# Redistributing the first phase (normalise, transpose, sequence convolution) over the engines: PE transposes, PSUM evacuation on the Vector engine, write-back of normalised pixels on GpSimd

A Trainium2 kernel in raw Bass, reviewed for correctness before it was run.

## The reference

~~~python
import numpy as np
import jax
import jax.numpy as jnp
def _softmax(x, axis=-1):
    return jax.nn.softmax(x, axis=axis)
def _gelu(x):
    return jax.nn.gelu(x, approximate=True)
def _silu(x):
    return jax.nn.silu(x)
def _sigmoid(x):
    return jax.nn.sigmoid(x)
def _layernorm(x, axis=-1, eps=1e-05):
    m = jnp.mean(x, axis=axis, keepdims=True)
    v = jnp.var(x, axis=axis, keepdims=True)
    return (x - m) / jnp.sqrt(v + eps)
def _scatter_add(tgt, idx, src, axis=0):
    return tgt.at[idx].add(src)
def _segment_sum(src, seg, n):
    return jax.ops.segment_sum(src, seg, n)
kernel_name = 'mk_metaformer_d1_conv_nchw512_r2_cfd832'
def setup_inputs(seed: int=0):
    np.random.seed(seed)
    _w = jnp.asarray
    def _rec_inputs():
        import jax
        import jax.numpy as jnp
        _gk = jax.random.key(seed)
        x = -0.0001905 + 1 * jax.random.normal(jax.random.fold_in(_gk, 1), (128, 256, 9, 9), jnp.float32)
        return x
    x = _rec_inputs()
    def _L0_conv_setup():
        import jax, jax.numpy as jnp
        import numpy as np
        BS, C, H, W = (128, 256, 9, 9)
        D = 9
        SPA_HEAD = 32
        HW = H * W
        EPS = 1e-05
        def _bn(x, p, axis=1):
            g, b, m, v = p
            sh = [1] * x.ndim
            sh[axis] = -1
            return (x - m.reshape(sh)) * (g.reshape(sh) * jax.lax.rsqrt(v.reshape(sh) + EPS)) + b.reshape(sh)
        def _conv2d(x, w, groups=1):
            return jax.lax.conv_general_dilated(x, w, (1, 1), 'SAME', dimension_numbers=('NCHW', 'OIHW', 'NCHW'), feature_group_count=groups)
        key = jax.random.key(seed)
        ks = list(jax.random.split(key, 16))
        def rn(k, shape, s=0.05):
            return (jax.random.normal(k, shape) * s).astype(jnp.float32)
        def bnp(k, c):
            k1, k2, k3, k4 = jax.random.split(k, 4)
            g = jax.random.uniform(k1, (c,), minval=0.5, maxval=1.5)
            v = jax.random.uniform(k4, (c,), minval=0.5, maxval=1.5)
            return jnp.stack([g, rn(k2, (c,)), rn(k3, (c,)), v]).astype(jnp.float32)
        return {'x': jax.random.normal(ks[0], (BS, C, H, W), jnp.float32), 'alpha': jnp.full((1,), 0.5, jnp.float32), 'sa_key_w': rn(ks[1], (C, 1, 3, 3)), 'sa_key_bn': bnp(ks[2], C), 'sa_att_w1': rn(ks[3], (C, 2 * C // SPA_HEAD, 1, 1)), 'sa_att_bn': bnp(ks[4], C), 'sa_att_w2': rn(ks[5], (SPA_HEAD, C // SPA_HEAD, 1, 1)), 'sa_att_b2': rn(ks[6], (SPA_HEAD,)), 'se_key_w': rn(ks[7], (HW, 1, D)), 'se_key_b': rn(ks[8], (HW,)), 'se_att_w1': rn(ks[9], (HW, 2 * HW)), 'se_att_bn': bnp(ks[10], HW), 'se_att_w2': rn(ks[11], (D, HW)), 'se_att_b2': rn(ks[12], (D,)), 'se_val_w': rn(ks[13], (C, 1, 3, 3)), 'se_val_b': rn(ks[14], (C,))}
    _L0_conv_all = _L0_conv_setup()
    _L0_conv_in = {k: v for k, v in _L0_conv_all.items() if k in ('alpha', 'sa_key_w', 'sa_key_bn', 'sa_att_w1', 'sa_att_bn', 'sa_att_w2', 'sa_att_b2', 'se_key_w', 'se_key_b', 'se_att_w1', 'se_att_bn', 'se_att_w2', 'se_att_b2', 'se_val_w', 'se_val_b')}
    del _L0_conv_all
    def _L0_ffn_setup():
        import jax, jax.numpy as jnp
        import numpy as np
        B, S, D, H, E = (4, 1024, 256, 512, 8)
        key = jax.random.key(seed)
        ks = jax.random.split(key, 4)
        x = jax.random.normal(ks[0], (B, S, D), jnp.float32)
        Wr = jax.random.normal(ks[1], (E, D), jnp.float32) * 0.02
        br = jnp.zeros((E,), jnp.float32)
        W1 = jax.random.normal(ks[2], (E, D, H), jnp.float32) * 0.02
        b1 = jnp.zeros((E, H), jnp.float32)
        W2 = jax.random.normal(ks[3], (E, H, D), jnp.float32) * 0.02
        b2 = jnp.zeros((E, D), jnp.float32)
        return {'x': x, 'Wr': Wr, 'br': br, 'W1': W1, 'b1': b1, 'W2': W2, 'b2': b2}
    _L0_ffn_all = _L0_ffn_setup()
    _L0_ffn_in = {k: v for k, v in _L0_ffn_all.items() if k in ('Wr', 'br', 'W1', 'b1', 'W2', 'b2')}
    del _L0_ffn_all
    return {'x': x, 'L0_conv_alpha': _L0_conv_in['alpha'], 'L0_conv_sa_key_w': _L0_conv_in['sa_key_w'], 'L0_conv_sa_key_bn': _L0_conv_in['sa_key_bn'], 'L0_conv_sa_att_w1': _L0_conv_in['sa_att_w1'], 'L0_conv_sa_att_bn': _L0_conv_in['sa_att_bn'], 'L0_conv_sa_att_w2': _L0_conv_in['sa_att_w2'], 'L0_conv_sa_att_b2': _L0_conv_in['sa_att_b2'], 'L0_conv_se_key_w': _L0_conv_in['se_key_w'], 'L0_conv_se_key_b': _L0_conv_in['se_key_b'], 'L0_conv_se_att_w1': _L0_conv_in['se_att_w1'], 'L0_conv_se_att_bn': _L0_conv_in['se_att_bn'], 'L0_conv_se_att_w2': _L0_conv_in['se_att_w2'], 'L0_conv_se_att_b2': _L0_conv_in['se_att_b2'], 'L0_conv_se_val_w': _L0_conv_in['se_val_w'], 'L0_conv_se_val_b': _L0_conv_in['se_val_b'], 'L0_ffn_Wr': _L0_ffn_in['Wr'], 'L0_ffn_br': _L0_ffn_in['br'], 'L0_ffn_W1': _L0_ffn_in['W1'], 'L0_ffn_b1': _L0_ffn_in['b1'], 'L0_ffn_W2': _L0_ffn_in['W2'], 'L0_ffn_b2': _L0_ffn_in['b2']}
def reference(x, L0_conv_alpha, L0_conv_sa_key_w, L0_conv_sa_key_bn, L0_conv_sa_att_w1, L0_conv_sa_att_bn, L0_conv_sa_att_w2, L0_conv_sa_att_b2, L0_conv_se_key_w, L0_conv_se_key_b, L0_conv_se_att_w1, L0_conv_se_att_bn, L0_conv_se_att_w2, L0_conv_se_att_b2, L0_conv_se_val_w, L0_conv_se_val_b, L0_ffn_Wr, L0_ffn_br, L0_ffn_W1, L0_ffn_b1, L0_ffn_W2, L0_ffn_b2):
    import jax
    import jax.numpy as jnp
    def _L0_conv_ref(x, alpha, sa_key_w, sa_key_bn, sa_att_w1, sa_att_bn, sa_att_w2, sa_att_b2, se_key_w, se_key_b, se_att_w1, se_att_bn, se_att_w2, se_att_b2, se_val_w, se_val_b):
        import jax, jax.numpy as jnp
        import numpy as np
        BS, C, H, W = (128, 256, 9, 9)
        D = 9
        SPA_HEAD = 32
        HW = H * W
        EPS = 1e-05
        def _bn(x, p, axis=1):
            g, b, m, v = p
            sh = [1] * x.ndim
            sh[axis] = -1
            return (x - m.reshape(sh)) * (g.reshape(sh) * jax.lax.rsqrt(v.reshape(sh) + EPS)) + b.reshape(sh)
        def _conv2d(x, w, groups=1):
            return jax.lax.conv_general_dilated(x, w, (1, 1), 'SAME', dimension_numbers=('NCHW', 'OIHW', 'NCHW'), feature_group_count=groups)
        bs, c, h, w = x.shape
        hw = h * w
        k = x.reshape(bs, c, hw).transpose(0, 2, 1)
        k1 = jax.lax.conv_general_dilated(k, se_key_w, (1,), [(D // 2, D // 2)], dimension_numbers=('NCH', 'OIH', 'NCH'), feature_group_count=hw) + se_key_b[None, :, None]
        k1 = k1.transpose(0, 2, 1).reshape(bs, c, h, w)
        q_flat = x.reshape(bs, 1, c * hw)
        k_flat = k1.reshape(bs, 1, c * hw)
        kq = jnp.stack([q_flat, k_flat], axis=2).reshape(bs, 2 * hw, c)
        a = jax.nn.relu(_bn(jnp.einsum('oi,bic->boc', se_att_w1, kq), se_att_bn))
        a = jnp.einsum('oi,bic->boc', se_att_w2, a) + se_att_b2[None, :, None]
        a = jax.nn.softmax(a, axis=1)
        v = _conv2d(x, se_val_w, groups=c) + se_val_b[None, :, None, None]
        pad_v = jnp.pad(v, ((0, 0), (D // 2, D // 2), (0, 0), (0, 0)))
        v_win = jnp.stack([pad_v[:, k0:k0 + c] for k0 in range(D)], axis=2)
        out1 = jnp.einsum('bcdhw,bdc->bchw', v_win, a) + k1
        k1s = jax.nn.relu(_bn(_conv2d(x, sa_key_w, groups=c), sa_key_bn))
        kq2 = jnp.stack([k1s, x], axis=2).reshape(bs, 2 * c, h, w)
        a2 = jax.nn.relu(_bn(_conv2d(kq2, sa_att_w1, groups=SPA_HEAD), sa_att_bn))
        a2 = _conv2d(a2, sa_att_w2, groups=SPA_HEAD) + sa_att_b2[None, :, None, None]
        a2 = jax.nn.softmax(a2.reshape(bs, SPA_HEAD, hw), axis=-1)
        k2 = jnp.broadcast_to(a2[:, :, None, :], (bs, SPA_HEAD, c // SPA_HEAD, hw)).reshape(bs, c, hw)
        out2 = k1s + (k2 * x.reshape(bs, c, hw)).reshape(bs, c, h, w)
        return alpha * out1 + (1.0 - alpha) * out2
    def _L0_ffn_ref(x, Wr, br, W1, b1, W2, b2):
        import jax, jax.numpy as jnp
        import numpy as np
        B, S, D, H, E = (4, 1024, 256, 512, 8)
        b, s, d = x.shape
        n = b * s
        e = Wr.shape[0]
        xf = x.reshape(n, d)
        logits = xf @ Wr.T + br
        probs = jax.nn.softmax(logits, axis=-1)
        top2_prob, top2_idx = jax.lax.top_k(probs, 2)
        comb = jnp.zeros((n, e), x.dtype).at[jnp.arange(n)[:, None], top2_idx].add(top2_prob)
        h = jax.nn.gelu(jnp.einsum('nd,edh->enh', xf, W1) + b1[:, None, :], approximate=False)
        o = jnp.einsum('enh,ehd->end', h, W2) + b2[:, None, :]
        y = jnp.einsum('ne,end->nd', comb, o)
        return y.reshape(b, s, d)
    def _gn(v, G=32, eps=1e-05):
        B_, C_, H_, W_ = v.shape
        g = v.reshape(B_, G, C_ // G, H_, W_)
        m = jnp.mean(g, axis=(2, 3, 4), keepdims=True)
        s = jnp.var(g, axis=(2, 3, 4), keepdims=True)
        return ((g - m) / jnp.sqrt(s + eps)).reshape(v.shape)
    def _ln_c(v, eps=1e-06):
        m = jnp.mean(v, axis=1, keepdims=True)
        s = jnp.var(v, axis=1, keepdims=True)
        return (v - m) / jnp.sqrt(s + eps)
    def _ln_t(v, eps=1e-05):
        m = jnp.mean(v, axis=-1, keepdims=True)
        s = jnp.var(v, axis=-1, keepdims=True)
        return (v - m) / jnp.sqrt(s + eps)
    def _to_tokens(v):
        B_, C_, H_, W_ = v.shape
        return v.reshape(B_, C_, H_ * W_).transpose(0, 2, 1)
    def _from_tokens(t, like):
        B_, C_, H_, W_ = like.shape
        return t.transpose(0, 2, 1).reshape(B_, C_, H_, W_)
    x = x + _L0_conv_ref(_ln_c(x), L0_conv_alpha, L0_conv_sa_key_w, L0_conv_sa_key_bn, L0_conv_sa_att_w1, L0_conv_sa_att_bn, L0_conv_sa_att_w2, L0_conv_sa_att_b2, L0_conv_se_key_w, L0_conv_se_key_b, L0_conv_se_att_w1, L0_conv_se_att_bn, L0_conv_se_att_w2, L0_conv_se_att_b2, L0_conv_se_val_w, L0_conv_se_val_b)
    t = _to_tokens(x)
    t = t + _L0_ffn_ref(_ln_t(t), L0_ffn_Wr, L0_ffn_br, L0_ffn_W1, L0_ffn_b1, L0_ffn_W2, L0_ffn_b2)
    x = _from_tokens(t, x)
    return x
_drawn_inputs = setup_inputs
def setup_inputs(seed=0):
    import zlib
    import numpy as np
    out = dict(_drawn_inputs(seed))
    spreads = {'L0_ffn_br': (0.0, 0.346), 'L0_ffn_b1': (0.0, 0.8), 'L0_ffn_b2': (0.0, 0.314)}
    factors = {'L0_conv_sa_att_w1': 40.628,
     'L0_conv_sa_att_w2': 37.856,
     'L0_conv_sa_att_b2': 64.0,
     'L0_conv_se_att_w1': 8.0,
     'L0_conv_se_att_w2': 8.0,
     'L0_conv_se_att_b2': 45.282,
     'L0_conv_se_val_b': 6.583,
     'L0_ffn_W1': 2.829}
    for name, (base, spread) in spreads.items():
        noise = np.random.default_rng([zlib.crc32(name.encode()), seed]).standard_normal(out[name].shape)
        drawn = base * np.exp(spread * noise) if base else spread * noise
        out[name] = jnp.asarray(drawn.astype(out[name].dtype))
    for name, factor in factors.items():
        out[name] = (out[name] * factor).astype(out[name].dtype)
    return out
~~~

## The kernel before

This version passed the check below.

Parts that the change does not touch are left out, as marked.

~~~python
import concourse.bass as bass
from concourse import mybir
from contextlib import ExitStack
BS, C, H, W = 128, 256, 9, 9
HW = H * W
TOKENS = BS * HW
HALVES = C // 128
PIX = 3
PIX_TURNS = HW // PIX
D = 9
EXPERTS, HID = 8, 512
BN_EPS, LN_C_EPS, LN_T_EPS = 1e-5, 1e-6, 1e-5
G = 4
GROUPS = BS // G
PAIRS = GROUPS // 2
TOK = G * HW
SUBS = 3
ROWS = SUBS * 128
TURNS = BS * HW // ROWS
KB = HID // 128
QUAD = 4
QUADS = C // QUAD
DEPTH = 4
CHUNK = 32
AUX = 4640
TAP_ROWS = 64 + 11
PIECE = 512
PIECES = EXPERTS * 4
WIDE = C + 2
WSCALE = 64.0
SLOTS = 256
REGION = BS * HW + SLOTS
MOST = (2 * BS * HW + EXPERTS * (SLOTS - 1)) // SLOTS
TILES = MOST + MOST % 2
BAND0, BAND1 = 132, 160
ZLEN = 264
BAND1_START = 96
CREDIT = 2
CREDITED = """k1_c k1_ev tr_c xt_c xb_c v_c ks_c pt_c e_c x1_c fin_c gel_c cv_p mb_p tq_p st_v0 st_v1
              st_v2 st_v3 lg_p raw_p msk_c t_c band_p w2_p xft_c lgr_c rl_p sent0 sent1 sent2 yo_c
              back_p tag_c idx2_c""".split()
def metaformer_kernel(nc, x, taps, tap_bn, tap_rows, toeplitz_mask, ident, band_masks, rot_masks, zstrings,
# ... lines 43 to 45 left out
    ALU, ACT, AX = mybir.AluOpType, mybir.ActivationFunctionType, mybir.AxisListType
    ctx = ExitStack()
    with ctx:
        def sb(name, shape, dt=fp32):
            return ctx.enter_context(nc.sbuf_tensor(name, shape, dt))
        def sem(name):
            return ctx.enter_context(nc.semaphore(name))
        def dram(name, shape):
            return nc.dram_tensor(name, shape, fp32, kind="Internal").ap()
# ... lines 55 to 117 left out
        ps = ctx.enter_context(nc.psum_tensor("ps", [128, 8, 512], fp32))
# ... lines 119 to 200 left out
        S = {n: sem(n) for n in names}
        def by_pixel(buf):
            return buf[:, :].rearrange("b (c p) -> b p c", p=HW)
        x1_s = big[:, :].rearrange("p (h t) -> p h t", h=HALVES)
        W_IN = 16 * 20
        block = ctx.enter_context(nc.Block())
        @block.sync
        def _(sp):
            half = C * HW // 2
            for h in range(HALVES):
                sp.dma_start(big[:, h * half:(h + 1) * half], x[:, h * half:(h + 1) * half]).then_inc(S[f"x_in{h}"], 16)
            n = 0
            for dst, src in ((ident_s[:, :], ident), (band_s[:, :], band_masks), (rot_s[:, :], rot_masks),
# ... lines 214 to 225 left out
            def load_bands(i, par):
                sp.wait_ge(S["k1_c"], i - 1 + CREDIT)
                src = u_d[bass.ds(i * PIX, PIX), :, :].rearrange("t c j -> c t j")
                sp.dma_start(u_s[:, par], src).then_inc(S[f"u_in{par}"], 16)
# ... lines 230 to 232 left out
            load_bands(PIX_TURNS - 1, 0)
            sp.wait_ge(S["k1_ev"], PIX_TURNS + CREDIT)
            sp.dma_start(k1_d[:, 0:tables_end], pool_[:, 0:tables_end]).then_inc(S["k1_out0"], 16)
            sp.wait_ge(S["k1_out0"], 16)
# ... lines 237 to 239 left out
            sp.dma_start(k1_d[:, tables_end:half], pool_[:, tables_end:half]).then_inc(S["k1_outm"], 16)
            sp.wait_ge(S["xb_c"], PIX_TURNS + CREDIT)
            with sp.Fori(0, QUADS // DEPTH) as i:
                part = bass.ds(i * (DEPTH * QUAD * HW), DEPTH * QUAD * HW)
                sp.dma_start(xn_d[:, part], big[:, part]).then_inc(S["xn_out"], 16)
                part = bass.ds(i * (DEPTH * QUAD * HW // 2) + half, DEPTH * QUAD * HW // 2)
                sp.dma_start(k1_d[:, part], pool_[:, part]).then_inc(S["k1_out1"], 16)
# ... lines 247 to 274 left out
            load_pair(0, first=True)
            with sp.Fori(1, PAIRS) as i:
                load_pair(i)
            sp.wait_ge(S["x1_c"], GROUPS + CREDIT)
            sp.dma_start(b2_s, bass.AP(ffn_b2.tensor, 0, [[0, 128], [1, EXPERTS * C]])).then_inc(S["b2_in"], 16)
            def load_piece(n, slot):
                if not isinstance(n, int) or n >= 3:
# ... lines 282 to 284 left out
            for n in range(3):
                load_piece(n, n)
            with sp.Fori(1, TURNS // 3) as i:
                for k in range(3):
                    load_piece(i * 3 + k, k)
# ... lines 290 to 310 left out
            for t in range(2):
                sp.wait_ge(S["tt_p"], t + 1)
                sp.wait_ge(S["tag_c"], t + 1 + CREDIT)
                load_rows(t + 2, t)
            with sp.Fori(1, TILES // 2 - 1) as i:
                for par in range(2):
                    t = i * 2 + par
                    sp.wait_ge(S["tt_p"], t + 1)
                    sp.sem_inc(S["settle_s"], 1)
                    sp.wait_ge(S["tag_c"], t + 1 + CREDIT)
                    load_rows(t + 2, par)
# ... lines 322 to 324 left out
            def load_results(r, par):
                if r >= 2:
                    sp.wait_ge(S["mix_c"], r - 1)
                for k in range(2):
                    at = k * TOKENS + r * ROWS
                    sp.dma_start(got_s[:, par, k * SUBS:(k + 1) * SUBS, :],
                                 y_d[at:at + ROWS, :].rearrange("(s q) c -> q s c", q=128)).then_inc(S[f"gat{par}"], 16)
            def store_group(g):
                sp.wait_ge(S["fin_c"], -(-(g + 1) * TOK // ROWS) + CREDIT)
                for h in range(HALVES):
                    sp.dma_start(out[g * G:(g + 1) * G, h * 128 * HW:(h + 1) * 128 * HW]
                                 .rearrange("b (c p) -> c b p", p=HW),
                                 x1_s[:, h, g * TOK:(g + 1) * TOK]
                                 .rearrange("c (b p) -> c b p", p=HW)).then_inc(S["out_s"], 16)
            g = 0
            for r in range(TURNS):
                load_results(r, r % 2)
                while g < GROUPS and -(-(g + 1) * TOK // ROWS) <= r - 2:
                    store_group(g)
                    g += 1
            while g < GROUPS:
                store_group(g)
                g += 1
            sp.wait_ge(S["out_s"], 16 * HALVES * GROUPS)
        @block.tensor
        def _(pe):
            pe.wait_ge(S["w_in"], W_IN)
            def turn_pixels(i, par):
                pe.wait_ge(S["xp_c"], i + 1)
                pe.wait_ge(S["xt_c"], i - 1 + CREDIT)
                for k in range(PIX):
                    for h in range(HALVES):
                        at = (k % 2) * C + h * 128
                        last = nc.tensor.matmul(ps[:, 2 * par + k // 2, at:at + 128], xp_s[:, par, k, h * 128:(h + 1) * 128],
                                                ident_s[:, :], start=True, stop=True)
                last.then_inc(S["tr_c"], 1)
            def convolve_pixels(i, par, come):
                pe.wait_ge(S[f"u_in{par}"], 16 * come)
                pe.wait_ge(S["xt_c"], i + 1 + CREDIT)
                pe.wait_ge(S["k1_ev"], i - 1 + CREDIT)
                for k in range(PIX):
                    b, at = 4 + 2 * par + k // 2, (k % 2) * C
                    nc.tensor.matmul(ps[:, b, at:at + 132], xt_s[:, par, k, 0:128], u_s[:, par, k, 4:136],
                                     start=True, stop=False, skip_group_check=True)
                    last = nc.tensor.matmul(ps[:, b, at + 124:at + 256], xt_s[:, par, k, 128:256],
                                            u_s[:, par, k, 0:132], start=False, stop=True, skip_group_check=True)
                last.then_inc(S["k1_c"], 1)
            turn_pixels(0, 0)
            with pe.Fori(0, PIX_TURNS // 2) as i:
                for par in range(2):
                    turn_pixels(i * 2 + par + 1, 1 - par)
                    convolve_pixels(i * 2 + par, par, i + 1)
            convolve_pixels(PIX_TURNS - 1, 0, PIX_TURNS // 2 + 1)
            pe.wait_ge(S["tab_c"], 1)
            pe.wait_ge(S["mask_in"], 16)
            def turn_quad(q, par):
                pe.wait_ge(S["xq_c"], q + 1)
                pe.wait_ge(S["pt_c"], q - 1 + CREDIT)
                for c in range(QUAD):
                    last = nc.tensor.matmul(ps[0:HW, 4 + par, c * BS:(c + 1) * BS], xq_s[:, par, c, :],
                                            ident_s[:, :], start=True, stop=True)
                last.then_inc(S["tq_p"], 1)
            per_chunk = CHUNK // QUAD
            with pe.Fori(0, C // CHUNK) as i:
                turn_quad(i * per_chunk, 0)
                pe.wait_ge(S["ks_c"], i * per_chunk + CREDIT)
                pe.wait_ge(S["tapc_c"], i + 1)
                for n in range(9):
# ... lines 393 to 396 left out
                    for m in range(9):
                        last = nc.tensor.matmul(flat[:, m * 2 * CHUNK:(m + 1) * 2 * CHUNK].rearrange("p (v c) -> p v c", v=2),
                                                mask_s[:, n * 9 + m, :],
                                                tapc_s[:, :, :],
                                                start=True, stop=True)
                    last.then_inc(S["mb_p"], 1)
                for k in range(per_chunk):
# ... lines 404 to 413 left out
                    for c in range(QUAD):
                        o = ps[:, b0 + c // 2, (c % 2) * 2 * HW:(c % 2 + 1) * 2 * HW]
                        last = nc.tensor.matmul(o, pt_s[:, par, c, :], m_s[:, k * QUAD + c, :, :]
                                                .rearrange("p v n -> p (v n)"), start=True, stop=True)
                    last.then_inc(S["cv_p"], 1)
            pe.wait_ge(S["phase_a"], 1)
            pe.wait_ge(S["ks_c"], QUADS + CREDIT)
            for h in range(HALVES):
                last = nc.tensor.matmul(ps[:, 6, 0:EXPERTS], ones_s[:, :], router_s[:, h, :], start=h == 0, stop=h == 1)
            last.then_inc(S["rm_p"], 1)
            def keys(g, par, i, first=False):
# ... lines 425 to 427 left out
                for n in range(2):
                    for k in range(2):
                        last = nc.tensor.matmul(ps[0:HW, n, :], se_w1_s[:, k, :],
                                                kq_s[:, par, k, 2 * n:2 * n + 2, :].rearrange("p b j -> p (b j)"),
                                                start=k == 0, stop=k == 1)
                    last.then_inc(S["se1_p"], 1)
            def spatial_1(g, par, i):
                pe.wait_ge(S[f"c_in{par}"], 64 * (i + 1))
                pe.wait_ge(S["e_c"], g + CREDIT)
                for h in range(HALVES):
                    nc.tensor.matmul(ps[:, 2 + h, 0:TOK], sa_w1_s[:, h, 0, :],
                                     kc_s[:, par, h, :, :].rearrange("p b n -> p (b n)"), start=True, stop=False)
                    nc.tensor.matmul(ps[:, 2 + h, 0:TOK], sa_w1_s[:, h, 1, :],
                                     xc_s[:, par, h, :, :].rearrange("p b n -> p (b n)"),
                                     start=False, stop=True).then_inc(S["sa1_p"], 1)
            def spatial_2(g):
                for h in range(HALVES):
                    pe.wait_ge(S["a2_c"], g * 2 + h + 1)
                    nc.tensor.matmul(ps[:, 2 + h, 0:TOK], sa_w2_s[:, h, :], a2_s[:, h, :],
                                     start=True, stop=True).then_inc(S["l2_p"], 1)
            def tap_logits(g, par):
                pe.wait_ge(S["a_c"], 2 * g + 2)
                pe.wait_ge(S["a2_c"], 2 * g + 1)
                for j in range(G * 2):
                    last = nc.tensor.matmul(ps[:, 2, TOK + j * D:TOK + (j + 1) * D],
                                            a_s[:, par, j // 2, (j % 2) * 128:(j % 2 + 1) * 128],
                                            se_w2_s[:, :], start=True, stop=True)
# ... lines 455 to 554 left out
            def up(t, par, first=False):
                e = pe.value_load(tabi_s[0:1, 1, bass.ds(t, 1)], min_val=0, max_val=EXPERTS - 1)
                pe.wait_ge(S["xlo_c"], t + 1)
                if not first:
                    pe.wait_ge(S["gel_c"], 4 * (t - 1) + CREDIT)
                pe.sem_inc(S["settle_p"], 1)
                for j in range(KB):
                    o = ps[:, 2 + 2 * par + j // 2, (j % 2) * SLOTS:(j % 2 + 1) * SLOTS]
                    n = 0
                    for k in range(HALVES):
                        for a, b in ((0, 0), (0, 1), (1, 0)):
                            last = nc.tensor.matmul(o, w_s[:, a, bass.ds(e * (4 * PIECE) + (k * HID + j * 128), 128)],
                                                    xh_s[:, par, b, k * SLOTS:(k + 1) * SLOTS],
                                                    start=n == 0, stop=n == 5)
                            n += 1
                    last.then_inc(S["h_p"], 1)
            def down(t, par):
# ... lines 572 to 574 left out
                for s in range(2):
                    n = 0
                    for j in range(KB):
                        for a, b in ((0, 0), (0, 1), (1, 0)):
                            last = nc.tensor.matmul(ps[:, 6 + par, s * C:(s + 1) * C],
                                                    hh_s[:, par, a, j, s * 128:(s + 1) * 128],
                                                    w_s[:, b, bass.ds(e * (4 * PIECE) + (2 * PIECE + j * C), C)],
# ... lines 582 to 588 left out
            up(0, 0, first=True)
            with pe.Fori(0, TILES // 2 - 1) as i:
                for k in range(2):
                    t = i * 2 + 1 + k
# ... lines 593 to 598 left out
            def back(r, par):
                pe.wait_ge(S["mix_c"], r + 1)
                pe.wait_ge(S["fin_c"], r - 1 + CREDIT)
                for h in range(HALVES):
                    for s in range(SUBS):
                        last = nc.tensor.transpose(ps[:, 2 * par + h, s * 128:(s + 1) * 128],
                                                   mix_s[:, par, s, h * 128:(h + 1) * 128], ident_s[:, :])
                last.then_inc(S["back_p"], 1)
            with pe.Fori(0, TURNS // 2) as i:
                for par in range(2):
                    back(i * 2 + par, par)
            back(TURNS - 1, 0)
        @block.vector
        def _(dve):
# ... lines 613 to 627 left out
            def pixel_statistics(first, pixels, run, chans, part):
                with dve.Fori(0, pixels // run) as i:
                    for k in range(run):
                        at = bass.ds(i * run + (first + k), 1)
                        ins = nc.vector.bn_stats(bn_s[:, at, part:part + 2, :].rearrange("p n e s -> p (n e s)"),
                                                 by_pixel(big)[:, at, chans].rearrange("p n c -> p (n c)"))
                    ins.then_inc(S["bn_c"], 1)
            dve.wait_ge(S["x_in0"], 16)
            pixel_statistics(0, early, unroll, slice(0, 128), 0)
            dve.wait_ge(S["x_in1"], 16)
            pixel_statistics(0, early, unroll, slice(128, C), 2)
            pixel_statistics(early, HW - early, 7, slice(0, C), 0)
            dve.wait_ge(S["bn_c"], 2 * early // unroll + (HW - early) // 7)
            mean, rstd, nmr = (stats[:, k, :] for k in range(3))
            for at, parts in ((slice(0, early), 2 * HALVES), (slice(early, HW), 2)):
                means, spreads = bn_s[:, at, 0:parts, 1], bn_s[:, at, 0:parts, 2]
                n = at.stop - at.start
                link(nc.vector.reduce_sum(mean[:, at], means, axis=AX.X))
                link(nc.vector.tensor_scalar(mean[:, at], mean[:, at], 1.0 / parts, None, ALU.mult))
                link(nc.vector.tensor_tensor(means, means, mean[:, at].unsqueeze(2).to_broadcast([128, n, parts]),
                                             ALU.subtract))
                link(nc.vector.tensor_tensor(means, means, means, ALU.mult))
                link(nc.vector.scalar_tensor_tensor(spreads, spreads, float(parts) / C, means, ALU.mult, ALU.add))
                link(nc.vector.reduce_sum(rstd[:, at], spreads, axis=AX.X))
                link(nc.vector.tensor_scalar(rstd[:, at], rstd[:, at], 1.0 / parts, None, ALU.mult))
            inverse_root(rstd, LN_C_EPS, 1.0, rstd)
            nc.vector.scalar_tensor_tensor(nmr, mean, -1.0, rstd, ALU.mult, ALU.mult).then_inc(S["norm"], 1)
            dve.wait_ge(S["w_in"], W_IN)
            def xn_back(i, par):
                dve.wait_ge(S["xp_c"], i + 1)
                dve.sem_inc(S["settle_v"], 1)
                nc.vector.tensor_copy(by_pixel(big)[:, bass.ds(i * PIX, PIX), :], xp_s[:, par]).then_inc(S["xb_c"], 1)
            def k1_out(i, par):
                dve.wait_ge(S["k1_c"], i + 1 + CREDIT)
                for k in range(0, PIX, 2):
                    n = min(2, PIX - k)
                    ins = nc.vector.tensor_tensor(by_pixel(pool_)[:, bass.ds(i * PIX + k, n), :],
                                                  ps[:, 4 + 2 * par + k // 2, 0:n * C].rearrange("p (k c) -> p k c", k=n),
                                                  kb_s[:, bass.ds(i * PIX + k, n)].unsqueeze(2).to_broadcast([128, n, C]),
                                                  ALU.add)
                ins.then_inc(S["k1_ev"], 1)
            xn_back(0, 0)
            xn_back(1, 1)
            with dve.Fori(0, PIX_TURNS // 2 - 1) as i:
                for par in range(2):
                    k1_out(i * 2 + par, par)
                    xn_back(i * 2 + par + 2, par)
            k1_out(PIX_TURNS - 3, 0)
            xn_back(PIX_TURNS - 1, 0)
            k1_out(PIX_TURNS - 2, 1)
            k1_out(PIX_TURNS - 1, 0)
            for p, ab in ((se_bn_s[:, :].unsqueeze(1), se_ab[:, :].unsqueeze(1)), (sa_bn_s, sa_ab)):
                gg, bb, mm, vv = (p[:, :, k:k + 1] for k in range(4))
                inverse_root(vv, BN_EPS, 1.0, ab[:, :, 0:1])
                link(nc.vector.tensor_tensor(ab[:, :, 0:1], ab[:, :, 0:1], gg, ALU.mult))
                link(nc.vector.tensor_tensor(ab[:, :, 2:3], ab[:, :, 0:1], mm, ALU.mult))
                link(nc.vector.tensor_tensor(ab[:, :, 1:2], bb, ab[:, :, 2:3], ALU.subtract))
            link(nc.vector.tensor_scalar(alpha_s[:, 1:2], alpha_s[:, 0:1], -1.0, 1.0, ALU.mult, ALU.add))
            dve.wait_ge(S["tab_in"], 48)
            link(nc.vector.memset(taph_s, 0.0))
            inverse_root(tapbn_s[:, 1, :], BN_EPS, 1.0, tapbn_s[:, 1, :])
            link(nc.vector.tensor_tensor(tapbn_s[:, 0, :], tapbn_s[:, 0, :], tapbn_s[:, 1, :], ALU.mult))
            link(nc.vector.tensor_scalar(tapbn_s[:, 0, :], tapbn_s[:, 0, :], taprow_s[:, 0:1], taprow_s[:, 1:2],
                                         ALU.mult, ALU.add))
            link(nc.vector.tensor_tensor(taps_s[:, 1, :], taps_s[:, 1, :], tapbn_s[:, 0, :], ALU.mult))
            for k in range(3):
                part = taph_s[32 * k:32 * k + 11]
                left = taps_s if k == 0 else tapr_s
                link(nc.vector.tensor_copy(part, left))
                if k < 2:
                    link(nc.vector.tensor_tensor(tapr_s, left, part, ALU.subtract))
            dve.wait_ge(S["k1_outm"], 16)
            nc.vector.memset(pt_s[:, :, :, :], 1.0).then_inc(S["tab_c"], 1)
            with dve.Fori(0, C // CHUNK) as i:
                dve.wait_ge(S["mb_p"], i * 9 + CREDIT)
                nc.vector.tensor_copy(tapc_s[:, :, :], taph_s[:, :, bass.ds(i * CHUNK, CHUNK)]).then_inc(S["tapc_c"], 1)
                for n in range(1, 9, 2):
# ... lines 705 to 967 left out
            dve.wait_ge(S["b2_in"], 16)
            dve.sem_inc(S["tab_r"], 1)
            def split_rows(t, par):
                dve.wait_ge(S["xhi_c"], t + 1)
                nc.vector.tensor_tensor(xh_s[:, par, 1, :], ps[:, par, :], xh_s[:, par, 0, :],
                                        ALU.subtract).then_inc(S["xlo_c"], 1)
            def tags(t, par):
                dve.wait_ge(S["idx2_c"], t - 1 + CREDIT)
                dve.sem_inc(S["settle_v"], 1)
                nc.vector.tensor_copy(tag_s[:, par], rin_s[:, par, :, C:WIDE]).then_inc(S["tag_c"], 1)
            def destinations(t, par, e):
                pos, first = tag_s[:, par, :, 0], tag_s[:, par, :, 1]
                dve.wait_ge(S["tag_c"], t + 1 + CREDIT)
                dve.sem_inc(S["settle_v"], 1)
                nc.vector.tensor_scalar(here_s[:, 0], pos, region_s[:, bass.ds(e, 1)], None, ALU.is_ge).then_inc(S["meta_c"], 1)
                dve.wait_ge(S["meta_c"], 2 * t + 1)
                dve.sem_inc(S["settle_v"], 1)
                nc.vector.scalar_tensor_tensor(here_s[:, 1], pos, beyond_s[:, bass.ds(e, 1)], here_s[:, 0],
                                               ALU.is_lt, ALU.mult).then_inc(S["meta_c"], 1)
                dve.wait_ge(S["meta_c"], 2 * t + 2)
                dve.sem_inc(S["settle_v"], 1)
                nc.vector.scalar_tensor_tensor(to_s[:, par], here_s[:, 1], -float(TOKENS), first,
                                               ALU.mult, ALU.add).then_inc(S["idx2_c"], 1)
# ... lines 991 to 1015 left out
            for k in range(2):
                dve_tile(1 + k, k, 0)
            with dve.Fori(1, TILES // 2 - 1) as i:
                for k in range(2):
                    dve_tile(i * 2 + 1 + k, k, i)
# ... lines 1021 to 1023 left out
            def combine(r, par):
                dve.wait_ge(S["mx0_c"], r + 1)
                dve.wait_ge(S["back_p"], r - 1 + CREDIT)
                dve.sem_inc(S["settle_v"], 1)
                for s in range(SUBS):
                    ins = nc.vector.scalar_tensor_tensor(mix_s[:, par, s, :], got_s[:, par, SUBS + s, :],
                                                         wt_s[:, bass.ds(r * 6 + (3 + s), 1)], got_s[:, par, s, :],
                                                         ALU.mult, ALU.add)
                ins.then_inc(S["mix_c"], 1)
            def finish(r, par):
                x1 = x1_s[:, :, bass.ds(r * ROWS, ROWS)]
                dve.wait_ge(S["back_p"], r + 1 + CREDIT)
                nc.vector.tensor_tensor(x1, x1, ps[:, 2 * par:2 * par + 2, 0:ROWS], ALU.add).then_inc(S["fin_c"], 1)
            combine(0, 0)
            with dve.Fori(0, TURNS // 2) as i:
                for par in range(2):
                    combine(i * 2 + par + 1, 1 - par)
                    finish(i * 2 + par, par)
            finish(TURNS - 1, 0)
        @block.scalar
        def _(act):
            act.wait_ge(S["var_c"], 1)
            nc.scalar.activation(stats[:, 1, :], stats[:, 1, :], ACT.Sqrt).then_inc(S["root_c"], 1)
            def normalise(i, par):
                act.wait_ge(S["tr_c"], i - 1 + CREDIT)
                act.wait_ge(S["xb_c"], i - 1 + CREDIT)
                for k in range(PIX):
                    at = bass.ds(i * PIX + k, 1)
                    ins = nc.scalar.activation(xp_s[:, par, k:k + 1, :], by_pixel(big)[:, at, :], ACT.Identity,
                                               bias=stats[:, 2, at], scale=stats[:, 1, at])
                ins.then_inc(S["xp_c"], 1)
            def transposed(i, par):
                act.wait_ge(S["tr_c"], i + 1 + CREDIT)
                act.wait_ge(S["k1_c"], i - 1 + CREDIT)
                nc.scalar.activation(xt_s[:, par].rearrange("p k c -> p (k c)"),
                                     ps[:, 2 * par:2 * par + 2, :].rearrange("p b n -> p (b n)")[:, 0:PIX * C],
                                     ACT.Copy).then_inc(S["xt_c"], 1)
            act.wait_ge(S["norm"], 1)
            normalise(0, 0)
            normalise(1, 1)
            with act.Fori(0, PIX_TURNS // 2 - 1) as i:
                for par in range(2):
                    transposed(i * 2 + par, par)
                    normalise(i * 2 + par + 2, par)
            transposed(PIX_TURNS - 3, 0)
            normalise(PIX_TURNS - 1, 0)
            transposed(PIX_TURNS - 2, 1)
            transposed(PIX_TURNS - 1, 0)
            for n, v in enumerate((se_ab[:, 0:1], sa_ab[:, :, 0:1])):
                act.wait_ge(S["var_c"], n + 2)
                nc.scalar.activation(v, v, ACT.Sqrt).then_inc(S["root_c"], 1)
            act.wait_ge(S["var_c"], 4)
            nc.scalar.activation(tapbn_s[:, 1, :], tapbn_s[:, 1, :], ACT.Sqrt).then_inc(S["root_c"], 1)
            act.wait_ge(S["tab_c"], 1)
            with act.Fori(0, C // CHUNK) as i:
                for n in range(0, 9, 2):
                    act.wait_ge(S["mb_p"], i * 9 + n + 1 + CREDIT)
                    if n == 0:
                        act.wait_ge(S["cv_p"], i * 8 + CREDIT)
                    flat = ps[0:HW + 1, 0:2, :].rearrange("p b n -> p (b n)")[:, 0:9 * 2 * CHUNK]
                    nc.scalar.activation(m_s[:, :, :, n * 9:(n + 1) * 9].rearrange("p c v m -> p m v c"),
                                         flat.rearrange("p (m v c) -> p m v c", m=9, v=2), ACT.Copy).then_inc(S["mb_e0"], 1)
                for k in range(CHUNK // QUAD):
                    q, par = i * (CHUNK // QUAD) + k, k % DEPTH
                    b0 = 6 if k % 2 == 0 else 2
                    act.wait_ge(S["cv_p"], q + 1 + CREDIT)
                    act.wait_ge(S[f"st_v{par}"], 32 * (i * (CHUNK // QUAD // DEPTH) + k // DEPTH) + CREDIT)
                    cv = ps[:, b0:b0 + 2, 0:4 * HW].rearrange("p k (c v n) -> p k c v n", c=2, v=2)
                    nc.scalar.activation(v_s[:, par].rearrange("p (k c) n -> p k c n", k=2), cv[:, :, :, 0, :],
                                         ACT.Copy).then_inc(S["v_c"], 1)
                    nc.scalar.activation(ks_s[:, par].rearrange("p (k c) n -> p k c n", k=2), cv[:, :, :, 1, :],
                                         ACT.Relu).then_inc(S["ks_c"], 1)
            act.wait_ge(S["phase_a"], 1)
            def residues(i):
                act.wait_ge(S["ar_c"], i + 1)
                act.wait_ge(S["raw_p"], 4 * i + CREDIT)
                nc.scalar.activation(arx_s.rearrange("p j (t n) -> p j t n", n=16),
                                     ar_s.unsqueeze(2).to_broadcast([128, G * 4, 8, 16]),
                                     ACT.Copy).then_inc(S["arx_c"], 1)
            def attentions(i, first=False):
                for par in range(2):
# ... lines 1105 to 1128 left out
            attentions(0, first=True)
            with act.Fori(1, PAIRS) as i:
                attentions(i)
            residues(PAIRS - 1)
            act.wait_ge(S["x1_c"], GROUPS + CREDIT)
            def tokens(r, slot):
                if not isinstance(r, int) or r > 2:
                    act.wait_ge(S["rl_p"], r - 2 + CREDIT)
                nc.scalar.activation(xs_s[slot], x1_s[:, :, bass.ds(r * ROWS, ROWS)], ACT.Copy).then_inc(S["xs_c"], 1)
            def deviations(r, slot):
                v = bs_s[:, slot, :, 8:9]
# ... lines 1140 to 1143 left out
            def rows(r, i, slot):
# ... lines 1145 to 1149 left out
                nc.scalar.activation(xf_s[:, slot, :, C + 1:WIDE], token_s[:, bass.ds(r * SUBS, SUBS)].unsqueeze(2),
                                     ACT.Copy).then_inc(S["xft_c"], 1)
            def high_piece(n, slot, come):
                act.wait_ge(S[f"wst_in{slot}"], 16 * come)
                nc.scalar.activation(w_s[:, 0, bass.ds(n * PIECE, PIECE)], stage_s[:, slot], ACT.Copy,
                                     scale=WSCALE).then_inc(S["whi_c"], 1)
            def act_turn(r, i, slot, ahead=2):
# ... lines 1157 to 1167 left out
            rows(0, 0, 0)
            with act.Fori(0, TURNS // 3 - 1) as i:
                for k in range(3):
                    act_turn(i * 3 + k, i, k)
# ... lines 1172 to 1176 left out
            def high_rows(t, par, first=False):
                act.wait_ge(S["tt_p"], t + 1)
                if not first:
                    act.wait_ge(S["h_p"], 4 * (t - 1))
                nc.scalar.activation(xh_s[:, par, 0, :], ps[:, par, :], ACT.Copy).then_inc(S["xhi_c"], 1)
            def gelu(t, par, first=False):
                e = act.value_load(tabi_s[0:1, 1, bass.ds(t, 1)], min_val=0, max_val=EXPERTS - 1)
# ... lines 1184 to 1189 left out
                                         bias=b1_s[:, bass.ds(e * KB + j, 1)], scale=1.0 / WSCALE).then_inc(S["gel_c"], 1)
            high_rows(0, 0, first=True)
            high_rows(1, 1, first=True)
            gelu(0, 0, first=True)
            with act.Fori(0, TILES // 2 - 1) as i:
                for k in range(2):
                    t = i * 2 + 1 + k
                    high_rows(t + 1, k)
                    gelu(t, 1 - k)
            gelu(TILES - 1, 1)
            def weigh(r, par, come):
                act.wait_ge(S[f"gat{par}"], 32 * come)
                for s in range(SUBS):
                    ins = nc.scalar.activation(got_s[:, par, s, :], got_s[:, par, s, :], ACT.Copy,
                                               scale=wt_s[:, bass.ds(r * 6 + s, 1)])
                ins.then_inc(S["mx0_c"], 1)
            with act.Fori(0, TURNS // 2) as i:
                for par in range(2):
                    weigh(i * 2 + par, par, i + 1)
            weigh(TURNS - 1, 0, TURNS // 2 + 1)
        @block.gpsimd
        def _(pool):
            for n in CREDITED:
                pool.sem_inc(S[n], CREDIT)
            pool.wait_ge(S["w_in"], W_IN)
            def settle():
                pool.sem_inc(S["settle_g"], 1)
            pool.wait_ge(S["tab_c"], 1)
            with pool.Fori(0, QUADS // 2) as i:
                for par in range(2):
                    q = i * 2 + par
                    pool.wait_ge(S["tq_p"], q - 1 + CREDIT)
                    settle()
                    nc.gpsimd.tensor_copy(xq_s[:, par].rearrange("p c n -> p (c n)"),
                                          big[:, bass.ds(q * (QUAD * HW), QUAD * HW)]).then_inc(S["xq_c"], 1)
            pool.wait_ge(S["phase_a"], 1)
            with pool.Fori(0, PAIRS) as i:
                for par in range(2):
                    g = i * 2 + par
                    pool.wait_ge(S[f"rk_in{par}"], 64 * (i + 1))
                    settle()
                    nc.gpsimd.tensor_scalar(kr_s[:, par], kr_s[:, par], alpha_s[:, 0:1], None, ALU.mult).then_inc(S["ch_g"], 1)
                    pool.wait_ge(S["ch_g"], g + 1)
                    settle()
                    nc.gpsimd.tensor_tensor(kr_s[:, par], kr_s[:, par], xr_s[:, par], ALU.add).then_inc(S["r1_c"], 1)
                    pool.wait_ge(S["band_p"], g - 1 + CREDIT)
                    settle()
                    for h in range(HALVES):
                        nc.gpsimd.dma_start(vc_s[:, par, h], v_d[bass.ds(g * G, G), h * 128 * HW:(h + 1) * 128 * HW]
                                            .rearrange("b (c p) -> c b p", p=HW)).then_inc(S[f"v_in{par}"], 16)
            def scatter(r, i, slot, relay=True):
                pool.wait_ge(S["xft_c"], r + 1 + CREDIT)
                pool.wait_ge(S["idx_c"], r + 1)
                settle()
                for k in range(6):
                    nc.gpsimd.indirect_dma_start(
                        out=rows_d[:, :], out_offset=bass.IndirectOffsetOnAxis(ap=idx_s[:, slot, k:k + 1], axis=0),
                        in_=xf_s[:, slot, k % 3, :], in_offset=None).then_inc(S[f"scat{slot}"], 16)
                if relay:
                    before, come = (slot + 2) % 3, (i + 1 if slot else i)
                    pool.wait_ge(S[f"scat{before}"], 96 * come)
                    pool.sem_inc(S[f"sent{before}"], 1)
            for r in range(3):
                scatter(r, 0, r, relay=r > 0)
            with pool.Fori(1, TURNS // 3) as i:
                for k in range(3):
                    scatter(i * 3 + k, i, k)
            def return_rows(t, par):
                pool.wait_ge(S["idx2_c"], t + 1 + CREDIT)
                pool.wait_ge(S["yo_c"], t + 1 + CREDIT)
                settle()
                for k in range(2):
                    nc.gpsimd.indirect_dma_start(
                        out=y_d[:, :], out_offset=bass.IndirectOffsetOnAxis(ap=to_s[:, par, k:k + 1], axis=0),
                        in_=yo_s[:, par, k, :], in_offset=None, bounds_check=2 * TOKENS - 1, oob_is_err=False).then_inc(S[f"yst{par}"], 16)
            with pool.Fori(0, TILES // 2) as i:
                for par in range(2):
                    return_rows(i * 2 + par, par)
def _shape_constants(np):
# ... lines 1269 to 1291 left out
    region = np.tile(np.arange(EXPERTS, dtype=np.float32) * REGION, (128, 1))
    tiles = np.arange(TILES, dtype=np.float32)[None]
    token = TOKENS + np.arange(TOKENS + SLOTS, dtype=np.float32).reshape(-1, 128).T
    lower = np.tile(np.tril(np.ones((EXPERTS, EXPERTS)), -1).reshape(1, -1), (128, 1))
    f = np.float32
    return toep, np.concatenate([band0, band1], 1).astype(f), rot.astype(f), rows, lower.astype(f), before, region, tiles, token
def kernel(**inputs):
# ... lines 1299 to 1345 left out
    for name, a in arrays.items():
        a = np.ascontiguousarray(a)
        feeds[f"in_{name}"] = a
        args.append(nc.dram_tensor(f"in_{name}", a.shape, mb.dt.from_np(a.dtype), kind="ExternalInput").ap())
    args.append(nc.dram_tensor("out_0", (BS, C * HW), mb.dt.float32, kind="ExternalOutput").ap())
# ... lines 1351 to 1354 left out
~~~

## The change

The first phase walks 27 turns of three pixels: normalise, transpose on the tensor engine, evacuate, convolve along channels, and write both the normalised pixels and k1 back. The change balances the engines. The Scalar engine only normalises, the Vector engine evacuates both the transposes and the convolution, and GpSimd, idle in this phase, copies the normalised pixels back into `big`. The identity matmuls become true PE transposes, and the existing two-deep buffers and credited semaphores are kept.

~~~diff
--- before.py
+++ after.py
@@ -354,10 +354,10 @@
                 pe.wait_ge(S["xt_c"], i - 1 + CREDIT)
                 for k in range(PIX):
                     for h in range(HALVES):
                         at = (k % 2) * C + h * 128
-                        last = nc.tensor.matmul(ps[:, 2 * par + k // 2, at:at + 128], xp_s[:, par, k, h * 128:(h + 1) * 128],
-                                                ident_s[:, :], start=True, stop=True)
+                        last = nc.tensor.transpose(ps[:, 2 * par + k // 2, at:at + 128],
+                                                   xp_s[:, par, k, h * 128:(h + 1) * 128], ident_s[:, :])
                 last.then_inc(S["tr_c"], 1)
             def convolve_pixels(i, par, come):
                 pe.wait_ge(S[f"u_in{par}"], 16 * come)
                 pe.wait_ge(S["xt_c"], i + 1 + CREDIT)
@@ -652,12 +652,14 @@
                 link(nc.vector.tensor_scalar(rstd[:, at], rstd[:, at], 1.0 / parts, None, ALU.mult))
             inverse_root(rstd, LN_C_EPS, 1.0, rstd)
             nc.vector.scalar_tensor_tensor(nmr, mean, -1.0, rstd, ALU.mult, ALU.mult).then_inc(S["norm"], 1)
             dve.wait_ge(S["w_in"], W_IN)
-            def xn_back(i, par):
-                dve.wait_ge(S["xp_c"], i + 1)
-                dve.sem_inc(S["settle_v"], 1)
-                nc.vector.tensor_copy(by_pixel(big)[:, bass.ds(i * PIX, PIX), :], xp_s[:, par]).then_inc(S["xb_c"], 1)
+            def transposed(i, par):
+                dve.wait_ge(S["tr_c"], i + 1 + CREDIT)
+                dve.wait_ge(S["k1_c"], i - 1 + CREDIT)
+                nc.vector.tensor_copy(xt_s[:, par].rearrange("p k c -> p (k c)"),
+                                      ps[:, 2 * par:2 * par + 2, :].rearrange("p b n -> p (b n)")[:, 0:PIX * C]
+                                      ).then_inc(S["xt_c"], 1)
             def k1_out(i, par):
                 dve.wait_ge(S["k1_c"], i + 1 + CREDIT)
                 for k in range(0, PIX, 2):
                     n = min(2, PIX - k)
@@ -665,17 +667,13 @@
                                                   ps[:, 4 + 2 * par + k // 2, 0:n * C].rearrange("p (k c) -> p k c", k=n),
                                                   kb_s[:, bass.ds(i * PIX + k, n)].unsqueeze(2).to_broadcast([128, n, C]),
                                                   ALU.add)
                 ins.then_inc(S["k1_ev"], 1)
-            xn_back(0, 0)
-            xn_back(1, 1)
-            with dve.Fori(0, PIX_TURNS // 2 - 1) as i:
+            transposed(0, 0)
+            with dve.Fori(0, PIX_TURNS // 2) as i:
                 for par in range(2):
+                    transposed(i * 2 + par + 1, 1 - par)
                     k1_out(i * 2 + par, par)
-                    xn_back(i * 2 + par + 2, par)
-            k1_out(PIX_TURNS - 3, 0)
-            xn_back(PIX_TURNS - 1, 0)
-            k1_out(PIX_TURNS - 2, 1)
             k1_out(PIX_TURNS - 1, 0)
             for p, ab in ((se_bn_s[:, :].unsqueeze(1), se_ab[:, :].unsqueeze(1)), (sa_bn_s, sa_ab)):
                 gg, bb, mm, vv = (p[:, :, k:k + 1] for k in range(4))
                 inverse_root(vv, BN_EPS, 1.0, ab[:, :, 0:1])
@@ -1051,25 +1049,13 @@
                     at = bass.ds(i * PIX + k, 1)
                     ins = nc.scalar.activation(xp_s[:, par, k:k + 1, :], by_pixel(big)[:, at, :], ACT.Identity,
                                                bias=stats[:, 2, at], scale=stats[:, 1, at])
                 ins.then_inc(S["xp_c"], 1)
-            def transposed(i, par):
-                act.wait_ge(S["tr_c"], i + 1 + CREDIT)
-                act.wait_ge(S["k1_c"], i - 1 + CREDIT)
-                nc.scalar.activation(xt_s[:, par].rearrange("p k c -> p (k c)"),
-                                     ps[:, 2 * par:2 * par + 2, :].rearrange("p b n -> p (b n)")[:, 0:PIX * C],
-                                     ACT.Copy).then_inc(S["xt_c"], 1)
             act.wait_ge(S["norm"], 1)
-            normalise(0, 0)
-            normalise(1, 1)
-            with act.Fori(0, PIX_TURNS // 2 - 1) as i:
+            with act.Fori(0, PIX_TURNS // 2) as i:
                 for par in range(2):
-                    transposed(i * 2 + par, par)
-                    normalise(i * 2 + par + 2, par)
-            transposed(PIX_TURNS - 3, 0)
+                    normalise(i * 2 + par, par)
             normalise(PIX_TURNS - 1, 0)
-            transposed(PIX_TURNS - 2, 1)
-            transposed(PIX_TURNS - 1, 0)
             for n, v in enumerate((se_ab[:, 0:1], sa_ab[:, :, 0:1])):
                 act.wait_ge(S["var_c"], n + 2)
                 nc.scalar.activation(v, v, ACT.Sqrt).then_inc(S["root_c"], 1)
             act.wait_ge(S["var_c"], 4)
@@ -1213,8 +1199,16 @@
                 pool.sem_inc(S[n], CREDIT)
             pool.wait_ge(S["w_in"], W_IN)
             def settle():
                 pool.sem_inc(S["settle_g"], 1)
+            def xn_back(i, par):
+                pool.wait_ge(S["xp_c"], i + 1)
+                settle()
+                nc.gpsimd.tensor_copy(by_pixel(big)[:, bass.ds(i * PIX, PIX), :], xp_s[:, par]).then_inc(S["xb_c"], 1)
+            with pool.Fori(0, PIX_TURNS // 2) as i:
+                for par in range(2):
+                    xn_back(i * 2 + par, par)
+            xn_back(PIX_TURNS - 1, 0)
             pool.wait_ge(S["tab_c"], 1)
             with pool.Fori(0, QUADS // 2) as i:
                 for par in range(2):
                     q = i * 2 + par
~~~

## The check

The check is the build for the chip, then a run in the instruction-level simulator with its race detector on. The run must end, and the outputs must be finite and agree with the reference within bounds. The ways it can end:

A. it passes
B. a data race: two accesses to the same memory (SBUF, PSUM or DRAM) that nothing orders, a PSUM bank conflict among them
C. a semaphore race: a wait that different increments can meet, or an increment or clear that is not ordered with a wait and can change what the wait sees
D. deadlock or hang: instructions wait on each other for ever, whether the build finds the cycle, the simulator stops, or the run times out
E. NaN or inf turns up in an output or on the way
F. wrong values: finite, but they differ from the reference by more than the check allows
G. a read of memory that was never written or still holds another tile's data, or an access out of bounds
H. the build refuses the kernel: no space, an operand or instruction that the hardware rules do not allow, or a check of the builder such as low-precision accumulation
I. the chip stops the program with an error

## The review, before the run

`PIX_TURNS` is 27, so each loop covers 26 turns of a step and one call outside it handles the remaining turn. `CREDIT` is 2. Counts below are without the credit.

**Transpose.** `nc.tensor.transpose(ps[...], xp_s[...], ident_s[:, :])` has the same form as `back`, which already ran. Each block is [128,128] and `ps` is fp32. If `xp_s` has the default fp32 dtype, values are exact. Safe.

**PSUM banks 0–3.** PE writes banks 2par and 2par+1. The Vector engine reads them after `tr_c` reaches i+1. PE refills them at turn i+2 only after `xt_c` reaches i+1. Safe.

**PSUM banks 4–7.** The `k1_c` and `k1_ev` pairing is unchanged. After the last `k1_out`, PE waits for `tab_c` before it reuses bank 4. Safe.

**xt_s.** `transposed(i)` waits for `k1_c` at i-1, so convolution i-2 has read the slot. Safe.

**xp_s inside the loop.** `normalise(i)` waits for `tr_c` and `xb_c` at i-1, so both readers of turn i-2 have finished. Safe.

**Deadlock.** The Vector order is T0, T1, K0, T2, K1 and so on. The PE order is P0, P1, C0, P2, C1 and so on. T(t+1) needs P(t+1) and C(t-1). C(t) needs T(t) and K(t-2). P(t+1) needs T(t-1) and X(t+1). X(i) needs GpSimd's copy i-2. No cycle exists. GpSimd passes `w_in` first, as the Vector engine did.

**Semaphores.** `xb_c` now has all its increments from GpSimd, and `xt_c` has its turn increments from the Vector engine. The `xt_c` credit precedes PE's first transpose and therefore the first Vector increment. The first-trip thresholds equal 1 and are met by credit. Safe.

**`big` against other engines.** `xn_back(i)` waits for `xp_c` at i+1, after the Scalar read of those pixels. SP waits for all 27 before storing `xn_d`. Safe.

**`big` on GpSimd itself.** This is the place that deserves least trust. After the 27 `xn_back` copies, GpSimd reads `big[:, bass.ds(q * (QUAD * HW), QUAD * HW)]` into `xq_s`. Quad 0 reads four channels over all 81 pixels, so it touches bytes from every `xn_back`.

The only gates are `pool.wait_ge(S["tab_c"], 1)` and a `tq_p` wait that is free at q=0. Formerly the Vector engine wrote `big` and later incremented `tab_c` itself, so `tab_c` covered the writes.

Now `tab_c` must be traced back. It comes from the memset after `k1_outm`, then SP's wait on `k1_ev` 27, convolution 26, and `normalise(26)`. That last one waits for `xb_c` at only 25. Copies 0 to 24 are covered. Copies 25 and 26, which write pixels 75 to 80, are not.

SP's wait for all 27 `xb_c` comes after it issues the `k1_outm` transfer, so it gives nothing to `tab_c`. GpSimd never waits on `xb_c`. `settle()` is only an increment and signals no completion.

What remains is program order on one engine. The Trainium skill's "GPSIMD Engine Reference" says the next Pool instruction is not held until the earlier one completes. Each core does read its own partitions here, so real stale data is less likely. The kernel nevertheless orders every other visible read after write on one engine by semaphore: `ch_g` around `kr_s` on GpSimd, plus `bn_c`, `tag_c`, `meta_c` and `link` on the Vector engine. A detector that needs those waits will report this pair.

If `xp_s` shares bytes with a later buffer, the last two copies' reads lose the same cover. The listing does not settle that.

**Numerics and uninitialised reads.** Both copies are exact, and all 27 turns fill `big`, `xt_s` and `pool_`. Safe.

A 18%, B 73%, C 2%, D 2%, E 0.5%, F 1.5%, G 1%, H 1.5%, I 0.5%.

Forecast: B.

## The result

The version failed with a data race.

~~~text
RaceCondition: Single-core race (core 0)
WRITE(aux) without proper synchronization with prior op READ(aux) which is Pool instruction #31, but this WRITE is only synchronized with Pool instructions through #29.
Prior Instruction I-5769 :  PL TensorCopy out=[dt.float32@big_set+78:[[20736, 128], [1, 3], [81, 256]]] in=[dt.float32@aux_set+1140:[[4640, 128], [1, 768]]]  update:S[xb_c]++1
Current Instruction I-3287 : DVE Memset wait:S[k1_outm]>=16 out=[dt.float32@aux_set+648:[[4640, 82], [1, 1024]]] mode=Const constant=1065353216  update:S[tab_c]++1
~~~

## The repair

A later version passed the same check. Against the failing version:

~~~diff
--- before.py
+++ after.py
@@ -689,18 +689,19 @@
                                          ALU.mult, ALU.add))
             link(nc.vector.tensor_tensor(taps_s[:, 1, :], taps_s[:, 1, :], tapbn_s[:, 0, :], ALU.mult))
             for k in range(3):
                 part = taph_s[32 * k:32 * k + 11]
                 left = taps_s if k == 0 else tapr_s
                 link(nc.vector.tensor_copy(part, left))
                 if k < 2:
                     link(nc.vector.tensor_tensor(tapr_s, left, part, ALU.subtract))
             dve.wait_ge(S["k1_outm"], 16)
+            dve.wait_ge(S["xb_c"], PIX_TURNS + CREDIT)
             nc.vector.memset(pt_s[:, :, :, :], 1.0).then_inc(S["tab_c"], 1)
             with dve.Fori(0, C // CHUNK) as i:
                 dve.wait_ge(S["mb_p"], i * 9 + CREDIT)
                 nc.vector.tensor_copy(tapc_s[:, :, :], taph_s[:, :, bass.ds(i * CHUNK, CHUNK)]).then_inc(S["tapc_c"], 1)
                 for n in range(1, 9, 2):
                     dve.wait_ge(S["mb_p"], i * 9 + n + 1 + CREDIT)
                     if n == 1:
                         dve.wait_ge(S["cv_p"], i * 8 + CREDIT)
                     flat = ps[0:HW + 1, 2:4, :].rearrange("p b n -> p (b n)")[:, 0:9 * 2 * CHUNK]
~~~

## Why

**The fault.** The change moves `xn_back`, the reader of `xp_s` that writes `big`, from the Vector engine to GpSimd. The Vector engine later executes `nc.vector.memset(pt_s[:, :, :, :], 1.0)`. Nothing makes that memset wait for GpSimd's last copies.

**The memory.** The message shows both views inside one allocation, `aux`. The copy reads 768 elements from offset 1140, which is 1140 to 1907. The memset writes 1024 elements from offset 648, which is 648 to 1671, on 82 partitions. They share elements 1140 to 1671.

**The trip.** The copy writes `big` from offset 78. `by_pixel(big)[:, bass.ds(i * PIX, PIX), :]` starts at i*3, so i is 26. This is `xn_back(PIX_TURNS - 1, 0)`, the last of the 27.

**What the memset knows of GpSimd.**
- Before the memset, the Vector engine waited for `tr_c` in `transposed(26)`. It also waited for `k1_outm`, which SP issues after `k1_ev` reaches 27 plus credit.
- Both chains go back to PE's turn 26, then to `xp_c` at 27, then to `normalise(26)`.
- That call waits with `act.wait_ge(S["xb_c"], i - 1 + CREDIT)`, which is 27. Two of those are credit, so 25 copies are covered: copies 0 to 24.
- Copies 25 and 26 are not covered. The message says "synchronized with Pool instructions through #29", while the read is #31. The gap of two fits, if each copy counts as one instruction; the numbering itself is not shown.

In the version before, the copies ran on the Vector engine, ahead of the memset in the same stream, so no cross-engine wait was needed. SP's `sp.wait_ge(S["xb_c"], PIX_TURNS + CREDIT)` does cover all 27 copies. It stands after the `k1_outm` transfer is issued, so it does nothing for the memset.

**The repair.** The one added line is `dve.wait_ge(S["xb_c"], PIX_TURNS + CREDIT)`, placed directly before the memset. The threshold is 29, which is met only when all 27 copies have incremented `xb_c`. The last read of `xp_s` is therefore complete before `pt_s` is written. This is a real ordering edge and not a silencing of the check.

The same line also puts every write of `big` by `xn_back` before `tab_c`. GpSimd waits for `tab_c` before it reads `big` into `xq_s`, so that pair is ordered too.

**Unrelated lines.** The `nc.tensor.transpose` calls and the move of `transposed` to the Vector engine are unchanged in the version that passed. So is GpSimd's `xn_back` loop itself.

**Not settled.** The report names one race. Since GpSimd's reads of `big` wait for the memset's `tab_c`, the memset comes first. The run therefore does not show whether the detector would also have reported the write and later read of `big` on GpSimd. If the two `xp_s` slots lie one after the other, slot 1 starts at 1908 and copy 25 would not touch `pt_s`; the allocation lines are left out.

## On a chip

The missing order is real on a chip: the Trainium skill's "Trainium Architecture — The Big Picture" says engines run in parallel and that unsynchronised access to the same memory is a hazard. A late GpSimd copy could put 1.0 into `big` for pixels 78 and 79 and part of pixel 80, on up to 82 partitions. By the code, the convolution, `k1_out` and two DMA stores stand between turn 26's transpose and the memset, so the copy would probably finish first; no chip run is shown.

## The review in hindsight

The letter was right. The deciding step was tracing `tab_c` back: "`normalise(26)`. That last one waits for `xb_c` at only 25. Copies 0 to 24 are covered." That arithmetic is the reported fault, and the message's gap between #29 and #31 fits it.

The review put the weight on another victim, GpSimd's own read of `big` after its own write. It came near the reported pair in two sentences, which name the reads but not the overwriting buffer: "If `xp_s` shares bytes with a later buffer, the last two copies' reads lose the same cover. The listing does not settle that." The layout of `aux` is in lines left out, so leaving that open was fair. The memset of `pt_s` itself, the instruction that overwrote the bytes, was treated only as the source of `tab_c`. Asking what that memset overwrites could have put the cross-engine pair first, though the layout needed to confirm it is left out; that pair does not depend on how the detector treats two instructions of one engine.

The clearances of the PSUM banks, `xt_s`, `xp_s` inside the loop and the absence of a cycle are consistent with the repaired version, which keeps those parts and passes.

## What to carry to other kernels

When a reader of a buffer moves to another engine, check what next overwrites that buffer's bytes, including buffers of a later phase that share the allocation. Program order together with that engine's own waits may have been the only protection before the move. A double-buffer wait with threshold i-1 by itself leaves the last two uses uncovered when the loop ends, so check that whatever next overwrites those bytes is ordered after the full count. A wait added for this must stand in the overwriting engine's stream or on a chain that reaches it.
